# A change to a kernel

A Trainium2 kernel in raw Bass. Each change is traced through the code before it is run; then its result is given, and at the end why.

## The inputs

From the reference program:

~~~python
kernel_name = 'mk_xattn_seq_d2_seqx_r4_2d4f19'
~~~

The reference program's inputs, by name, type and shape:

~~~text
x: float32 [16, 100, 512]
ctx_2048: float32 [16, 361, 512]
mask_Bx1xSxS2_ff0: float32 [16, 1, 100, 361]
mask_BxS2_bf1: bool [16, 361]
L0_xattn_Wq: float32 [512, 512]
L0_xattn_bq: float32 [512]
L0_xattn_Wk: float32 [512, 128]
L0_xattn_bk: float32 [128]
L0_xattn_Wv: float32 [512, 128]
L0_xattn_bv: float32 [128]
L0_xattn_Wo: float32 [512, 512]
L0_xattn_bo: float32 [512]
L0_xattn_gamma: float32 [512]
L0_xattn_beta: float32 [512]
L1_xattn_Wq: float32 [512, 512]
L1_xattn_Wk: float32 [512, 512]
L1_xattn_Wv: float32 [512, 512]
L1_xattn_Wo: float32 [512, 512]
L1_xattn_ln_gamma: float32 [512]
L1_xattn_ln_beta: float32 [512]
L1_xattn_gate: float32 [1]
~~~

## The kernel

This version passes the check below. Parts that the changes do not touch are left out, as marked.

~~~python
from contextlib import ExitStack
import concourse.bass as bass
from concourse import mybir
F32 = mybir.dt.float32
F32R = mybir.dt.float32r
U8 = mybir.dt.uint8
ALU = mybir.AluOpType
ACT = mybir.ActivationFunctionType
P = 128
BIG = 3.0e38
def wait_from(engine, semaphore, count):
    if not isinstance(count, int) or count > 0:
        engine.wait_ge(semaphore, count)
def two_layer_cross_attention(nc, x_rows, x_cols, ctx_rows, ctx_cols, mask0, mask1,
                              wq0, wk0, wv0, wo0, wq1, wk1, wv1, wo1, columns, rows, identity, repeat, out):
    NB, T, D = x_rows.shape
    S = ctx_rows.shape[1]
    C = D // P
    KVH, HD0 = 8, 16
    GR = D // (KVH * HD0)
    HD1 = 32
    SC = 3
    SP = -(-S // SC)
    SE = S + (S & 1)
    SW = 364
    PW = (SC - 1) * SP + P
    NH = 48
    HALF = 8
    NHALF = NH // HALF
    NJ = 4
    NPAIR, L0P = NH // 2, 16
# ... lines 32 to 35 left out
    with ExitStack() as ctx:
        def sb(name, shape, dt=F32):
            return ctx.enter_context(nc.sbuf_tensor(name, shape, dt))
        def sem(name):
            return ctx.enter_context(nc.semaphore(name))
# ... lines 41 to 43 left out
        WO1 = sb("WO1", [P, C, D])
# ... lines 45 to 47 left out
        WV1h, WV1l = sb("WV1h", [P, C, D], F32R), sb("WV1l", [P, C, D], F32R)
# ... lines 49 to 51 left out
        ROWS = sb("ROWS", [P, P + 3 * D + 1])
        BO0, G0, B0 = ROWS[:, P:P + D], ROWS[:, P + D:P + 2 * D], ROWS[:, P + 2 * D:P + 3 * D]
        GT = ROWS[:, P + 3 * D:P + 3 * D + 1]
# ... lines 55 to 57 left out
        AT = sb("AT", [P, C, SW])
        TH, TL = sb("TH", [P, C, SW], F32R), sb("TL", [P, C, SW], F32R)
# ... lines 60 to 68 left out
        K0S = sb("K0S", [P, 4, SW], F32R)
# ... lines 70 to 73 left out
        Q0S = sb("Q0S", [P, 2, 4, GR, T], F32R)
# ... lines 75 to 77 left out
        PT = sb("PT", [P, 2, HALF, SC * T])
        V1_flat = V1[:, :, :].rearrange("p a b -> p (a b)")
        PT_flat = PT[:, :, :, :].rearrange("p a b c -> p (a b c)")
        WV1_AT = HALF * SC * T
# ... lines 82 to 84 left out
        OT = sb("OT", [P, C, T])
        R0, Y = sb("R0", [P, D]), sb("Y", [P, D])
# ... lines 87 to 91 left out
        k_scr = nc.dram_tensor("k_scr", (2, 2, P // 2, SW), F32, kind="Internal").ap()
        k1_scr = nc.dram_tensor("k1_scr", (2, 2, P, 2, SW), F32, kind="Internal").ap()
        q_scr = nc.dram_tensor("q_scr", (2, P, GR * T), F32, kind="Internal").ap()
        SCO = ctx.enter_context(nc.psum_tensor("SCO", [P, 3, 512], F32))
        TP = ctx.enter_context(nc.psum_tensor("TP", [P, 2, 512], F32))
        OA = ctx.enter_context(nc.psum_tensor("OA", [P, 512], F32))
        PJ = ctx.enter_context(nc.psum_tensor("PJ", [P, 2, 512], F32))
        l_k0, l_v0, l_q1, l_v1, l_o = sem("l_k0"), sem("l_v0"), sem("l_q1"), sem("l_v1"), sem("l_o")
        l_k1 = [sem(f"l_k1{c}") for c in range(C)]
        l_sm, l_row, l_rp = sem("l_sm"), sem("l_row"), sem("l_rp")
        l_ct, l_nat, l_xt, l_xn = sem("l_ct"), sem("l_nat"), sem("l_xt"), sem("l_xn")
        l_mk0, l_mk1 = sem("l_mk0"), sem("l_mk1")
        kst, kld, qld = ([sem(f"{n}{par}") for par in range(2)] for n in ("kst", "kld", "qld"))
        k1st, k1ld = ([sem(f"{n}{half}") for half in range(2)] for n in ("k1st", "k1ld"))
        qst, ost, l_id = sem("qst"), sem("ost"), sem("l_id")
        rep_id, rep_mm, rep_act, rep_dve = sem("rep_id"), sem("rep_mm"), sem("rep_act"), sem("rep_dve")
        k0w_h, v0w_h, k1w_h, v1w_h = sem("k0w_h"), sem("v0w_h"), sem("k1w_h"), sem("v1w_h")
        k0w_l, v0w_l, k1w_l, v1w_l, w_q0 = sem("k0w_l"), sem("v0w_l"), sem("k1w_l"), sem("v1w_l"), sem("w_q0")
        gate_t, w_q0b, pad_zero, nat_zero = sem("gate_t"), sem("w_q0b"), sem("pad_zero"), sem("nat_zero")
        wk_g, wk_cm, wk_c, wv_g, wv_cm, wv_c = (sem("wk_g"), sem("wk_cm"), sem("wk_c"), sem("wv_g"), sem("wv_cm"),
                                                sem("wv_c"))
        kb_mm, kb_ev, vb_ev, gb_mm, gb_ev = (sem("kb_mm"), sem("kb_ev"), sem("vb_ev"), sem("gb_mm"),
                                             sem("gb_ev"))
        rs_mm, rs_ev, k1_f, k1_b, y_b = sem("rs_mm"), sem("rs_ev"), sem("k1_f"), sem("k1_b"), sem("y_b")
        pool_zero, q0_zero = sem("pool_zero"), sem("q0_zero")
        ct_h, ct_h2, ct_l, ct_l2, th_free = sem("ct_h"), sem("ct_h2"), sem("ct_l"), sem("ct_l2"), sem("th_free")
        k0_mm, k0_h, k0_l = sem("k0_mm"), sem("k0_h"), sem("k0_l")
# ... lines 119 to 122 left out
        v1_mm, v1_ev = sem("v1_mm"), sem("v1_ev")
        mk1_a, mk1_b = sem("mk1_a"), sem("mk1_b")
        scored, shifted, prob = sem("scored"), sem("shifted"), sem("prob")
        pt_mm, pt_act, pt_dve = sem("pt_mm"), sem("pt_act"), sem("pt_dve")
# ... lines 127 to 131 left out
        q1_mm, q1_h, q1_l, out1_mm, fin = sem("q1_mm"), sem("q1_h"), sem("q1_l"), sem("out1_mm"), sem("fin")
        met_dve, met_pool, met_sp = sem("met_dve"), sem("met_pool"), sem("met_sp")
        def spans(counts):
            ends = {}
            at = 0
            for k in sorted(counts):
                ends[k] = (at, at + counts[k])
                at += counts[k]
            return ends
        K1_CHAIN = 2 * 3 * C - 10
        K1_EARLY = spans({16: 4, 17: 5, 18: 4, 19: 4, 20: 4, 21: 4, 22: 3, 23: 4})
        K1_EARLY = {p: (i + K1_CHAIN, j + K1_CHAIN) for p, (i, j) in K1_EARLY.items()}
        K1_AHEAD = K1_EARLY[23][1]
# ... lines 145 to 151 stand in the diff
        PV1_TAIL = {3: (5, 0, 6)}
        K1_BANK = (0, 1, 0, 1)
        REP_BANK = (SCO[:, 0, 0:C * T], SCO[:, 1, 0:C * T], TP[:, 1, 0:C * T], TP[:, 0, 0:C * T])
# ... lines 155 to 158 left out
        def flat(w):
            return w[:, :, :].rearrange("p c n -> p (c n)")
        block = ctx.enter_context(nc.Block())
        @block.sync
        def _(sp):
            def load_ctx_cols(q):
                sp.dma_start(AT[:, :, 0:S], ctx_cols[q]).then_inc(l_ct, 16)
            def load_ctx_rows(q):
                full = (SC - 1) * SP
# ... lines 168 to 197 stand in the diff
                dst = k1_scr[:, m // 2, :, m % 2, :].rearrange("h p s -> p h s")
                sp.dma_start(dst, K1HL[:, m % 2, :, :].bitcast(F32)).then_inc(k1st[m // 2], 16)
            def load_keys1(b, half):
                sp.wait_ge(k1st[half], 32 * b + 32)
                for term in range(4):
                    src = k1_scr[term % 2, half].rearrange("(j d) m f -> d j (m f)", d=HD1)
                    dst = K1S[32 * term:32 * term + 32, :, 2 * half:2 * half + 2, :].bitcast(F32)
                    sp.dma_start(dst.rearrange("d j m s -> d j (m s)"), src).then_inc(k1ld[half], 16)
            sp.dma_start(COLS[:, :], columns).then_inc(l_sm, 16)
            sp.dma_start(BV0C[:, :], rows[0:P].rearrange("(p o) -> p o", o=1)).then_inc(l_sm, 16)
# ... lines 208 to 212 left out
            sp.dma_start(XT, x_cols[0]).then_inc(l_xt, 16)
            sp.dma_start(V1_flat[:, C * P:2 * C * P], wv0.rearrange("p c n -> p (c n)")).then_inc(l_v0, 16)
# ... lines 215 to 225 stand in the diff
            sp.dma_start(R0[0:T, :], x_rows[0]).then_inc(l_xn, 16)
            sp.wait_ge(wk_c, C)
            sp.dma_start(WQ1[:, :, :], wq1).then_inc(l_o, 16)
            sp.wait_ge(k1w_l, 1)
            for G in range(2):
                for j in range(NJ):
                    ct, jh = 2 * (j % 2) + G, j // 2
                    sp.dma_start(WO0[32 * ct:32 * ct + 32, 2 * jh:2 * jh + 2, :],
                                 wo0[32 * j:32 * j + 32, 2 * G:2 * G + 2, :]).then_inc(l_o, 16)
            sp.wait_ge(wv_c, C)
            sp.dma_start(WO1[:, :, :], wo1).then_inc(l_o, 16)
            def batch(b, first):
# ... lines 238 to 240 left out
                sp.wait_ge(ct_l, b + 1)
# ... lines 242 to 261 left out
                if not first:
# ... lines 263 to 267 left out
                    sp.dma_start(R0[0:T, :], x_rows[b]).then_inc(l_xn, 16)
# ... lines 269 to 276 left out
            sp.wait_ge(scored, NH * (NB - 1) - 8)
            load_keys1(NB - 1, 0)
            store_keys1(NB - 1, 2)
            store_keys1(NB - 1, 3)
            load_keys1(NB - 1, 1)
            sp.wait_ge(fin, NB - 1)
# ... lines 283 to 291 stand in the diff
                pe.matmul(dst, wh, xh, start=start, stop=False)
                pe.matmul(dst, wl, xh, start=False, stop=False)
                return pe.matmul(dst, wh, xl, start=False, stop=stop)
            def mm3_step(term, dst, wh, wl, xh, xl, start, stop):
                w, x = ((wh, xh), (wl, xh), (wh, xl))[term]
                return pe.matmul(dst, w, x, start=start and term == 0, stop=stop and term == 2)
            def keys0(steps=range(3 * C)):
                for i in steps:
# ... lines 300 to 302 left out
                    if i == 3 * C - 1:
                        last.then_inc(k0_mm, 1)
# ... lines 305 to 323 left out
            def score(b, k):
                dst = SCO[0:T, k % 2, 0:SE]
                if k < 32:
                    G, j, gh, gl = head0(k)
                    pe.matmul(dst, Q0S[:, G, j, 2 * gh + gl, :], K0S[:, j, 0:SE],
                              start=True, stop=True).then_inc(scored, 1)
                else:
                    m, j = (k - 32) // 4, k % 4
                    pe.matmul(dst, Q1S[:, j, m, :], K1S[:, j, m, 0:SE], start=True, stop=True).then_inc(scored, 1)
            def transpose_probs(b, p):
                for k in (2 * p, 2 * p + 1):
                    pe.wait_ge(prob, NH * b + k + 1)
                    if k % 2 == 0:
                        wait_from(pe, pt_dve, NPAIR * b + p - 1)
                    else:
                        wait_from(pe, pt_act, NPAIR * b + p)
                    for c in range(SC):
# ... lines 341 to 352 stand in the diff
                        if h < 4:
                            jh, gh = divmod(h, 2)
                            head = 4 * (j % 2) + 2 * jh + j // 2
                            lhs = V0P[0:SP, c, head, (HD0, 0)[gh]:(HD0, 0)[gh] + 32]
                            rhs = PT[0:SP, h % 2, :, c * T:(c + 1) * T].rearrange("p (a j) t -> p a j t", j=NJ)[:, :, j, :]
                            last = pe.matmul(OA[32 * j:32 * j + 32, 0:2 * T], lhs, rhs,
                                             start=gh == 0 and c == 0, stop=gh == 1 and c == SC - 1)
                        else:
                            m = 2 * (h - 4) + ml
                            head = 4 * m + j
                            last = pe.matmul(OA[32 * j:32 * j + 32, m * T:(m + 1) * T],
                                             V1[0:SP, c, head * HD1:(head + 1) * HD1],
                                             PT[0:SP, h % 2, 4 * ml + j, c * T:(c + 1) * T],
# ... lines 366 to 373 stand in the diff
                last.then_inc(sums_t, 1)
            def out0(b):
                for half in range(2):
                    cols = slice(half * (D // 2), (half + 1) * (D // 2))
# ... lines 378 to 380 left out
            def out1(b, steps):
                for i in steps:
                    half, c = divmod(i, C)
                    cols = slice(half * (D // 2), (half + 1) * (D // 2))
                    last = pe.matmul(PJ[0:T, 1, cols], OT[:, c, :], WO1[:, c, cols], start=c == 0, stop=c == C - 1)
                    if i == 2 * C - 1:
                        last.then_inc(out1_mm, 1)
# ... lines 388 to 393 left out
            def keys1(q, i):
                m, c, term = i // (3 * C), i // 3 % C, i % 3
                cols = slice(m * P, (m + 1) * P)
# ... lines 397 to 400 left out
            def repeated_keys(n):
                for i in range(n):
                    pe.matmul(PJ[:, 1, 0:SW], WK1h[:, i % C, 0:P], TH[:, i % C, :], start=True, stop=True)
            V1_BANK = (PJ[0:SP, 0, :], PJ[0:SP, 1, :], PJ[0:SP, 0, :])
            def values1(b, steps):
                for i in steps:
                    s, c, term = i // (3 * C), i // 3 % C, i % 3
                    rows = slice(s * SP, (s + 1) * SP)
                    last = mm3_step(term, V1_BANK[s], TH[:, c, rows], TL[:, c, rows], WV1h[:, c, :], WV1l[:, c, :],
                                    c == 0, c == C - 1)
                    if i % (3 * C) == 3 * C - 1:
                        last.then_inc(v1_mm, 1)
                    elif s == SC - 1 and term == 2:
                        last.then_inc(th_free, 1)
# ... lines 415 to 445 left out
            def first_keys1_steps(p):
                for i in range(*FIRST_K1_STEPS.get(p, (0, 0))):
                    if i == 0:
                        pe.wait_ge(k1w_l, 1)
                    elif i == 6 * C:
                        pe.wait_ge(k1_f, 1)
                    elif i == 9 * C:
                        pe.wait_ge(k1_f, 2)
                    keys1(0, i)
# ... lines 455 to 462 stand in the diff
                            pe.wait_ge(v1w_l, 1)
                    elif i == 3 * C:
                        if first:
                            pe.wait_ge(k1_f, 4)
                        else:
                            pe.wait_ge(fin, b)
                    elif i == 6 * C:
# ... lines 470 to 485 stand in the diff
                    if p in PV1_TAIL and not first:
                        h, i, j = PV1_TAIL[p]
                        out_half(b - 1, h, range(i, j))
                    if p in PV0_PARTS:
                        h, i, j = PV0_PARTS[p]
                        out_half(b, h, range(i, j))
                        if p == 12:
                            sums_transposed(b, 0)
                    if p == 4 and not first:
                        pe.wait_ge(k1_f, 4 * b + 4)
                        sums_transposed(b - 1, 2)
                    if first:
# ... lines 498 to 504 stand in the diff
                    elif first and p == 1:
                        pe.wait_ge(wv_c, C)
                        rstd_rows(0)
                    elif first and p == 2:
                        pe.wait_ge(v0_ev, 1)
                        pe.wait_ge(kb_ev, 1)
# ... lines 511 to 518 left out
                    elif not first:
                        transpose_probs(b - 1, NPAIR - 2 + p)
                if more:
                    pe.wait_ge(l_xt, 16 * b + 32)
# ... lines 523 to 549 stand in the diff
                    pe.wait_ge(rep_id, 1)
                out0(b)
                if more:
                    pe.wait_ge(ct_h2, b + 2)
                    pe.wait_ge(ct_l, b + 2)
                    keys0(range(6, 12))
                    pe.wait_ge(q0_l, 4 * b + 8)
                    values0()
                    pe.wait_ge(v1_ev, 3 * b + 3)
# ... lines 559 to 565 stand in the diff
                    last = pe.transpose(SCO[:, c // 2 * 2, c * T:(c + 1) * T], Y[0:T, c * P:(c + 1) * P], ident[0:T, 0:T])
                    if c % 2 == 1:
                        last.then_inc(yt_mm, 1)
                if more:
                    for i in range(2, 4):
# ... lines 571 to 577 stand in the diff
                        if m == 0 and c == 2:
                            pe.wait_ge(yt_ev, 2 * b + 2)
# ... lines 580 to 591 left out
                for j in range(NJ):
                    r = slice(32 * j, 32 * j + 32)
                    for hl in range(2):
                        last = pe.matmul(REP_BANK[j], RP[r, hl, :], QHL[r, hl, :, :].rearrange("p m t -> p (m t)"),
                                         start=hl == 0, stop=hl == 1)
                    last.then_inc(rep_mm, 1)
                if more:
                    for i in range(10, K1_CHAIN):
                        if i == 3 * C:
# ... lines 601 to 607 stand in the diff
                        pe.wait_ge(k1ld[0], 64 * b + 64)
                    elif p == 17:
                        pe.wait_ge(rep_act, 2 * b + 2)
                    elif p == 20:
# ... lines 612 to 645 left out
                out_half(b, 4, range(6))
            batch(0, True, True)
# ... lines 648 to 661 stand in the diff
                dve.wait_ge(l_ct, 16 * q + 16)
                dve.tensor_copy(TH[:, c, :], AT[:, c, :]).then_inc(ct_h, 1)
                dve.wait_ge(ct_h, 2 * q + c + 1)
                dve.tensor_tensor(TL[:, c, :], AT[:, c, :], TH[:, c, :].bitcast(F32), ALU.subtract).then_inc(ct_l2, 1)
            def split_ctx_high(q):
                dve.wait_ge(l_ct, 16 * q + 16)
                dve.tensor_copy(TH[:, 2:4, :], AT[:, 2:4, :]).then_inc(ct_h2, 1)
            def keys0_low(q):
                dve.wait_ge(k0_h, q + 1)
                dve.scalar_tensor_tensor(out=KHL[:, 1, :], in0=SCO[:, 1, 0:SW], scalar=BK0[:, 0:1],
                                         in1=KHL[:, 0, :].bitcast(F32), op0=ALU.add, op1=ALU.subtract)\
                    .then_inc(k0_l, 1)
# ... lines 674 to 689 left out
            def keys1_scaled(b, m):
                dve.wait_ge(k1_mm, 4 * b + m + 1)
                wait_from(dve, k1_l, 4 * b + m)
                if m == 0:
                    dve.wait_ge(v0_tr, b + 1)
                    dve.wait_ge(rs_ev, b + 1)
                dve.tensor_tensor(K1F[:, :], PJ[:, K1_BANK[m], 0:SW], RSB[:, :], ALU.mult).then_inc(k1_f, 1)
# ... lines 697 to 703 left out
            def probs_out(b, p):
                k = 2 * p + 1
                dve.wait_ge(pt_mm, NH * b + k + 1)
                h = p // 4
                if p == 4 and b == 0:
                    dve.wait_ge(v1w_l, 1)
                if p % 4 == 0:
                    wait_from(dve, pv, NHALF * b + h - 1)
                dve.tensor_copy(PT[0:SP, h % 2, 2 * (p % 4) + 1, :], turned(k)[0:SP, 0:SC * T]).then_inc(pt_dve, 1)
            def repeat_sums(b, u):
                dve.wait_ge(prob, NH * b + 16 * u + 16)
                wait_from(dve, sums_x, 3 * b + u)
                dve.reciprocal(RSM[0:T, :], SM[0:T, 16 * u:16 * u + 16]).then_inc(rcp, 1)
                if u == 1:
                    return
                wait_from(dve, attn, 3 * b + u)
                dve.wait_ge(rcp, 3 * b + u + 1)
                sums = RSM[0:T, :]
                if u < 2:
                    src = sums.rearrange("p (a g j) -> p g j a", a=2, g=2).unsqueeze(4).to_broadcast([T, 2, NJ, 2, HD0])
                    dve.tensor_copy(SX[0:T, 0:2, :].rearrange("p g (j a d) -> p g j a d", j=NJ, a=2), src)\
                        .then_inc(sums_x, 1)
                else:
                    src = sums.unsqueeze(2).to_broadcast([T, 16, HD1])
                    dve.tensor_copy(SX[0:T, :, :].rearrange("p m (j d) -> p (m j) d", j=NJ), src).then_inc(sums_x, 1)
            def unit_outputs(b, u):
# ... lines 730 to 732 left out
                dst = OT[:, 2 * u:2 * u + 2, :] if u < 2 else OT[:, :, :]
                dve.tensor_tensor(dst.rearrange("p c t -> p (c t)"), OA[:, 0:n], RI[:, 0:n], ALU.mult)\
                    .then_inc(attn, 1)
            def result(b):
                dve.wait_ge(gate_t, 1)
                dve.wait_ge(out1_mm, b + 1)
                dve.wait_ge(y_b, b + 1)
                dve.scalar_tensor_tensor(out=R0[0:T, :], in0=PJ[0:T, 1, :], scalar=GT[0:T, 0:1], in1=Y[0:T, :],
                                         op0=ALU.mult, op1=ALU.add).then_inc(fin, 1)
            dve.memset(AT[:, :, S:SW], 0.0).then_inc(pad_zero, 1)
            dve.memset(V1[:, SC - 1, :], 0.0).then_inc(nat_zero, 1)
            dve.memset(RSB[:, :], 1.0).then_inc(pad_zero, 1)
            dve.memset(Q0S[64:128, 0, :, :, :].bitcast(F32), 0.0).then_inc(q0_zero, 1)
            dve.memset(Q0S[0:64, 1, :, :, :].bitcast(F32), 0.0).then_inc(q0_zero, 1)
            dve.wait_ge(pad_zero, 2)
# ... lines 748 to 757 stand in the diff
            for c in range(C):
# ... lines 759 to 770 stand in the diff
            queries0_low(0)
            for s in range(SC):
# ... lines 773 to 777 left out
            for c in range(C):
                dve.scalar_tensor_tensor(out=WV1_raw[:, c, :], in0=OA[:, :], scalar=-1.0 / D,
                                         in1=WO1[:, c, :], op0=ALU.mult, op1=ALU.add)\
                    .then_inc(wv_c, 1)
            dve.wait_ge(pool_zero, 3)
# ... lines 783 to 790 stand in the diff
                        keys1_scaled(b, 2)
                    elif not first and p == 5:
# ... lines 793 to 799 left out
                    if first and p == 5:
                        dve.wait_ge(l_row, 16)
# ... lines 802 to 817 left out
                    if more and p == 13:
                        ctx_mean(b + 1)
                probs_out(b, 13)
# ... lines 821 to 828 stand in the diff
                        dve.wait_ge(th_free, 3 * b + c + 1)
                        split_ctx(b + 1, c)
                unit_outputs(b, 1)
                if more:
                    queries0_low(b + 1)
                dve.wait_ge(xb, b + 1)
                for half in range(2):
                    cols = slice(half * (D // 2), (half + 1) * (D // 2))
                    dve.wait_ge(out0_mm, 2 * b + half + 1)
                    dve.tensor_tensor(R0[0:T, cols], SCO[0:T, 2 - 2 * half, cols], R0[0:T, cols], ALU.add).then_inc(res, 1)
                    dve.wait_ge(res, 2 * b + half + 1)
                    dve.bn_stats(YST[0:T, half, :], R0[0:T, cols]).then_inc(y_st, 1)
# ... lines 841 to 848 left out
                for half in range(2):
                    cols = slice(half * (D // 2), (half + 1) * (D // 2))
# ... lines 851 to 853 left out
                for half in range(2):
                    cols = slice(half * (D // 2), (half + 1) * (D // 2))
# ... lines 856 to 868 left out
                for p in range(L0P, NPAIR):
# ... lines 870 to 874 left out
                    elif more and p == 20:
                        keys1_scaled(b + 1, 1)
                    shift(b, 2 * p + 1)
            batch(0, True, True)
            for b in range(1, NB - 1):
# ... lines 880 to 890 stand in the diff
                act.wait_ge(k0_mm, q + 1)
                wait_from(act, k1st[1], 32 * q)
                act.activation(KHL[:, 0, :], SCO[:, 1, 0:SW], ACT.Identity, bias=BK0[:, 0:1]).then_inc(k0_h, 1)
            def values0_copied(q, bank=PJ[:, 1, :]):
# ... lines 895 to 897 left out
                act.activation(V0T[:, :], bank[:, 0:SC * SP], ACT.Identity, bias=BV0C[:, 0:1]).then_inc(v0_t, 1)
# ... lines 899 to 913 left out
            def probs_out(b, p):
                k = 2 * p
                act.wait_ge(pt_mm, NH * b + k + 1)
                h = p // 4
                if p == 4 and b == 0:
                    act.wait_ge(v1w_l, 1)
                if p % 4 == 0:
                    wait_from(act, pv, NHALF * b + h - 1)
                act.activation(PT[0:SP, h % 2, 2 * (p % 4), :], turned(k)[0:SP, 0:SC * T], ACT.Copy).then_inc(pt_act, 1)
            def repeat_sums(b):
                act.wait_ge(attn, 3 * b + 1)
                act.wait_ge(rcp, 3 * b + 2)
# ... lines 926 to 934 stand in the diff
                act.activation(V1[0:SP, s, :], bank, ACT.Copy, scale=CRS[0:SP, s:s + 1]).then_inc(v1_ev, 1)
            def keys1_high(b, m, first):
                act.wait_ge(k1_b, 4 * b + m + 1)
                if m >= 2:
                    act.wait_ge(k1st[0], 32 * b + 32)
                elif not first:
                    act.wait_ge(k1st[1], 32 * b)
                if m == 1:
                    for par in range(2):
                        act.wait_ge(kst[par], 16 * b + 16)
                act.activation(K1HL[:, m % 2, 0, :], K1F[:, :], ACT.Copy).then_inc(k1_h, 1)
            def rstd_out(q):
                act.wait_ge(rs_mm, q + 1)
                wait_from(act, k1_f, 4 * q)
                act.activation(RSB[:, 0:SC * SP], OA[:, 0:SC * SP], ACT.Copy).then_inc(rs_ev, 1)
            act.wait_ge(l_sm, 32)
            for c in range(C):
                act.wait_ge(l_k1[c], 16)
                act.activation(WQ1[:, c, :], WK1_raw[:, c, :], ACT.Copy, scale=G1[:, c:c + 1])\
                    .then_inc(wk_g, 1)
# ... lines 955 to 960 stand in the diff
            act.activation(KB[:, :], TP[:, 1, 0:C], ACT.Copy).then_inc(kb_ev, 1)
            act.wait_ge(l_v0, 16)
            act.activation(flat(WV0h), V1_flat[:, C * P:2 * C * P], ACT.Copy).then_inc(v0w_h, 1)
# ... lines 964 to 966 left out
            act.activation(flat(WK1h), flat(WK1_raw), ACT.Copy).then_inc(k1w_h, 1)
            queries0_high(0)
            act.wait_ge(l_v1, 16)
            for c in range(C):
                act.activation(WO1[:, c, :], WV1_raw[:, c, :], ACT.Copy, scale=G1[:, c:c + 1])\
                    .then_inc(wv_g, 1)
# ... lines 973 to 978 stand in the diff
                        unit_sums(b - 1, 2, C * T)
                    if p > 0:
# ... lines 981 to 989 left out
                    if p == 13:
                        unit_sums(b, 0, 2 * T)
                    if first and p == 1:
                        act.wait_ge(pool_zero, 3)
                        values0_out(0, SCO[:, 2, :])
# ... lines 995 to 1008 stand in the diff
                        keys1_high(b, 3, first)
                    if p == 12:
# ... lines 1011 to 1033 stand in the diff
                    .then_inc(q1_h, 1)
                if more:
                    values0_out(b + 1)
# ... lines 1037 to 1042 left out
                for p in range(L0P + 1, NPAIR):
# ... lines 1044 to 1053 left out
                    if first and p == 21:
                        act.wait_ge(gb_mm, 1)
                        act.activation(GB[:, :], OA[:, :], ACT.Copy, scale=GT[:, 0:1]).then_inc(gb_ev, 1)
            batch(0, True, True)
            for b in range(1, NB - 1):
# ... lines 1059 to 1067 stand in the diff
            def split_ctx_low(q):
                pool.wait_ge(ct_h2, q + 1)
                pool.tensor_tensor(TL[:, 2:4, :], AT[:, 2:4, :], TH[:, 2:4, :].bitcast(F32), ALU.subtract)\
                    .then_inc(ct_l, 1)
            def ctx_rstd(q):
                pool.wait_ge(c_mv, 3 * q + 3)
                pool.sem_inc(met_pool, 1)
                pool.tensor_scalar(CVE[0:SP, :], CMV[0:SP, :, 1], EPS1, None, ALU.add).then_inc(c_ve, 1)
                pool.wait_ge(c_ve, q + 1)
                pool.tensor_tensor(CRS[0:SP, :], CVE[0:SP, :], mhalf[0:SP, :], ALU.pow).then_inc(c_rs, 1)
            def keys1_low(b, m):
                pool.wait_ge(k1_f, 4 * b + m + 1)
                pool.tensor_tensor(K1F[:, :], K1F[:, :], KB[:, m:m + 1].to_broadcast([P, SW]), ALU.add)\
                    .then_inc(k1_b, 1)
                pool.wait_ge(k1_h, 4 * b + m + 1)
                pool.tensor_tensor(K1HL[:, m % 2, 1, :], K1F[:, :], K1HL[:, m % 2, 0, :].bitcast(F32),
# ... lines 1084 to 1098 stand in the diff
                keys1_low(b, 2)
                pool.wait_ge(l_mk1, 16 * b + 16)
                wait_from(pool, shifted, NH * b)
                pool.sem_inc(met_pool, 1)
                pool.tensor_scalar(MK1[0:T, :], MU[0:T, :], -1.0, BIG, ALU.add, ALU.mult).then_inc(mk1_a, 1)
                pool.wait_ge(mk1_a, b + 1)
                pool.sem_inc(met_pool, 1)
                pool.tensor_scalar(MK1[0:T, :], MK1[0:T, :], BIG, None, ALU.mult).then_inc(mk1_b, 1)
                keys1_low(b, 3)
                pool.wait_ge(l_xn, 16 * b + 16)
                pool.tensor_tensor(R0[0:T, :], R0[0:T, :], BO0[0:T, :], ALU.add).then_inc(xb, 1)
                if more:
                    split_ctx_low(b + 1)
                    pool.wait_ge(v1_ev, 3 * b + 3)
# ... lines 1113 to 1125 left out
def kernel(**inputs):
# ... lines 1127 to 1130 left out
    D, C, KVH, HD, GR = 512, 4, 8, 16, 4
# ... lines 1132 to 1167 left out
~~~

## The check

Each version is built for the chip and then run in the instruction-level simulator with its race detector on. The run must end, and the outputs must be finite and agree with the reference within bounds. A version can fail by a data race, a semaphore race, a deadlock, NaN or inf, wrong values, a read of memory that it has not written, or a refusal by the build. The simulator fills memory that was never written with NaN and refuses most reads of bytes that still belong to an earlier tile.

## Change 1, to the kernel above

~~~diff
--- before.py
+++ after.py
@@ -145,7 +145,8 @@
         K1_LATE = spans({0: 2})
         K1_STEPS = {p: (i + K1_AHEAD, j + K1_AHEAD) for p, (i, j) in K1_LATE.items()}
         V1_STEPS = spans({1: 3, 2: 3, 4: 3, 5: 3, 10: 4, 11: 4, 12: 2, 13: 5, 14: 5, 15: 4})
-        FIRST_K1_STEPS = spans({0: 4, 1: 6, 2: 7, 3: 7, 4: 7, 5: 5, 6: 6, 7: 6})
+        LAST_V1_STEPS = spans({1: 3, 2: 3, 4: 3, 5: 3, 10: 2, 11: 2, 12: 2, 13: 2, 14: 2, 15: 2, 16: 12})
+        FIRST_K1_STEPS = spans({-1: 8, 0: 4, 1: 4, 2: 4, 3: 4, 4: 6, 5: 6, 6: 6, 7: 6})
         FIRST_V1_STEPS = spans({8: 4, 9: 4, 10: 4, 11: 6, 12: 6, 13: 4, 14: 4, 15: 4})
         OUT1_STEPS = {6: (0, 3), 7: (3, 6), 8: (6, 8)}
         PV0_PARTS = {9: (0, 0, 3), 12: (1, 0, 3)}
@@ -168,30 +169,38 @@
                 sp.dma_start(NAT[0:SP, 0:SC - 1, :],
                              ctx_rows[q, 0:full, :].rearrange("(c p) d -> p c d", p=SP)).then_inc(l_nat, 16)
                 sp.dma_start(NAT[0:S - full, SC - 1, :], ctx_rows[q, full:S, :]).then_inc(l_nat, 16)
-            def spread_heads0(q):
+            def store_queries0(q):
                 sp.wait_ge(q0_h, 4 * q + 4)
                 sp.wait_ge(q0_l, 4 * q + 4)
                 sp.dma_start(q_scr.rearrange("h p t -> p h t"),
                              QHL[:, :, :, :].bitcast(F32).rearrange("p h g t -> p h (g t)")).then_inc(qst, 16)
+            def store_keys0(q):
                 sp.wait_ge(k0_h, q + 1)
                 sp.wait_ge(k0_l, q + 1)
                 for par in range(2):
                     sp.dma_start(k_scr[par].rearrange("h p s -> p h s"), KHL[64 * par:64 * par + 64, :, :].bitcast(F32))\
                         .then_inc(kst[par], 16)
+            def load_queries0(q, par):
                 sp.wait_ge(qst, 16 * q + 16)
+                for hl in range(2):
+                    src = q_scr[hl, 64 * par:64 * par + 64, :].rearrange("(d i) t -> d (i t)", i=4)
+                    for copy in range(2):
+                        at = 64 * par + 32 * hl + 16 * copy
+                        dst = Q0S[at:at + 16, par, :, :, :].bitcast(F32).rearrange("d i g t -> d (i g t)")
+                        sp.dma_start(dst, src).then_inc(qld[par], 16)
+            def load_keys0(q, par):
+                sp.wait_ge(kst[par], 16 * q + 16)
+                src = k_scr[par].rearrange("a (d i) s -> (a d) (i s)", i=4)
+                for copy in range(2):
+                    at = 64 * par + 32 * copy
+                    dst = K0S[at:at + 32, :, :].bitcast(F32).rearrange("d i s -> d (i s)")
+                    sp.dma_start(dst, src).then_inc(kld[par], 16)
+            def spread_heads0(q):
+                store_queries0(q)
+                store_keys0(q)
                 for par in range(2):
-                    for hl in range(2):
-                        src = q_scr[hl, 64 * par:64 * par + 64, :].rearrange("(d i) t -> d (i t)", i=4)
-                        for copy in range(2):
-                            at = 64 * par + 32 * hl + 16 * copy
-                            dst = Q0S[at:at + 16, par, :, :, :].bitcast(F32).rearrange("d i g t -> d (i g t)")
-                            sp.dma_start(dst, src).then_inc(qld[par], 16)
-                    sp.wait_ge(kst[par], 16 * q + 16)
-                    src = k_scr[par].rearrange("a (d i) s -> (a d) (i s)", i=4)
-                    for copy in range(2):
-                        at = 64 * par + 32 * copy
-                        dst = K0S[at:at + 32, :, :].bitcast(F32).rearrange("d i s -> d (i s)")
-                        sp.dma_start(dst, src).then_inc(kld[par], 16)
+                    load_queries0(q, par)
+                    load_keys0(q, par)
             def store_keys1(b, m):
                 sp.wait_ge(k1_h, 4 * b + m + 1)
                 sp.wait_ge(k1_l, 4 * b + m + 1)
@@ -215,11 +224,16 @@
             sp.dma_start(PT_flat[:, WV1_AT:WV1_AT + C * D], wv1.rearrange("p c n -> p (c n)")).then_inc(l_v1, 16)
             sp.dma_start(ident[:, :], identity).then_inc(l_id, 16)
             sp.dma_start(MK0[0:T, :], mask0[0]).then_inc(l_mk0, 16)
+            store_keys0(0)
             sp.wait_ge(k0w_l, 1)
             sp.wait_ge(v0w_l, 1)
             sp.wait_ge(nat_zero, 1)
             load_ctx_rows(0)
-            spread_heads0(0)
+            for par in range(2):
+                load_keys0(0, par)
+            store_queries0(0)
+            for par in range(2):
+                load_queries0(0, par)
             sp.dma_start(ROWS[:, :], rows.partition_broadcast(P)).then_inc(l_row, 16)
             sp.dma_start(SX[:, 0:2, :], repeat).then_inc(l_rp, 16)
             sp.dma_start(MU[0:T, :], mask1[0].partition_broadcast(T)).then_inc(l_mk1, 16)
@@ -283,9 +297,11 @@
             sp.dma_start(out[NB - 2], R0[0:T, :]).then_inc(ost, 16)
             sp.wait_ge(ost, 16 * (NB - 1))
             sp.dma_start(R0[0:T, :], x_rows[NB - 1]).then_inc(l_xn, 16)
-            sp.wait_ge(fin, NB)
-            sp.dma_start(out[NB - 1], R0[0:T, :]).then_inc(ost, 16)
-            sp.wait_ge(ost, 16 * NB)
+            for half in range(2):
+                cols = slice(half * (D // 2), (half + 1) * (D // 2))
+                sp.wait_ge(fin, NB + half)
+                sp.dma_start(out[NB - 1][:, cols], R0[0:T, cols]).then_inc(ost, 16)
+            sp.wait_ge(ost, 16 * NB + 16)
         @block.tensor
         def _(pe):
             def mm3(dst, wh, wl, xh, xl, start, stop):
@@ -341,12 +357,12 @@
                         last = pe.transpose(turned(k)[:, c * T:(c + 1) * T], PR[0:T, k % NPR, c * SP:c * SP + P],
                                             ident[0:T, 0:T])
                     last.then_inc(pt_mm, 1)
-            def out_half(b, h, parts):
+            def out_half(b, h, parts, pairs=0):
                 for part in parts:
                     ml, c = divmod(part, SC)
-                    if part == 0:
-                        pe.wait_ge(pt_act, NPAIR * b + 4 * h + 4)
-                        pe.wait_ge(pt_dve, NPAIR * b + 4 * h + 4)
+                    if part == 0 or pairs and part == 3:
+                        pe.wait_ge(pt_act, NPAIR * b + 4 * h + (pairs or 4))
+                        pe.wait_ge(pt_dve, NPAIR * b + 4 * h + (pairs or 4))
                         if h % 2 == 0:
                             wait_from(pe, attn, 3 * b + h // 2)
                     for j in range(NJ):
@@ -366,8 +382,8 @@
                                              start=c == 0, stop=c == SC - 1)
                     if part == (2 if h < 4 else 5):
                         last.then_inc(pv, 1)
-            def sums_transposed(b, u):
-                dst = OA[:, 2 * T:4 * T] if u < 2 else PJ[:, 1, :]
+            def sums_transposed(b, u, at=None):
+                dst = at if at is not None else OA[:, 2 * T:4 * T] if u < 2 else PJ[:, 1, :]
                 pe.wait_ge(sums_x, 3 * b + u + 1)
                 for m in range(2 if u < 2 else C):
                     last = pe.transpose(dst[:, m * T:(m + 1) * T], SX[0:T, m, :], ident[0:T, 0:T])
@@ -455,8 +471,8 @@
             def keys1_steps(b, p):
                 for i in range(*K1_STEPS.get(p, (0, 0))):
                     keys1(b, i)
-            def values1_steps(b, first, p):
-                for i in range(*(FIRST_V1_STEPS if first else V1_STEPS).get(p, (0, 0))):
+            def values1_steps(b, first, p, more=True):
+                for i in range(*(FIRST_V1_STEPS if first else V1_STEPS if more else LAST_V1_STEPS).get(p, (0, 0))):
                     if i == 0:
                         pe.wait_ge(k1_f, 4 * b + 3)
                         if first:
@@ -470,16 +486,18 @@
                         pe.wait_ge(v1_ev, 3 * b + 1)
                     values1(b, (i,))
             def batch(b, first, more):
+                if first:
+                    first_keys1_steps(-1)
                 for p in range(L0P):
                     if p == 0:
-                        for G in range(2):
-                            pe.wait_ge(kld[G], 32 * b + 32)
-                            pe.wait_ge(qld[G], 64 * b + 64)
                         if first:
                             pe.wait_ge(q0_zero, 2)
                         else:
                             pe.wait_ge(v0_ev, b + 1)
                     for k in (2 * p, 2 * p + 1):
+                        if p == 0:
+                            pe.wait_ge(kld[k], 32 * b + 32)
+                            pe.wait_ge(qld[k], 64 * b + 64)
                         if k >= 2 or not first:
                             pe.wait_ge(shifted, NH * b + k - 1)
                         score(b, k)
@@ -498,7 +516,7 @@
                         first_keys1_steps(p)
                     else:
                         keys1_steps(b, p)
-                    values1_steps(b, first, p)
+                    values1_steps(b, first, p, more)
                     if first and p == 0:
                         pe.wait_ge(l_id, 16)
                         values0_transposed(0, SCO[:, 2, :])
@@ -523,27 +541,29 @@
                     pe.wait_ge(v1_ev, 3 * b + 2)
                     queries0(range(4))
                 else:
-                    pe.wait_ge(v1_ev, 3 * b + 2)
-                    repeated_keys(4)
+                    out_half(b, 2, range(3))
                 transpose_probs(b, 14)
                 if more:
                     queries0(range(4, 10))
                 else:
-                    repeated_keys(6)
+                    pe.wait_ge(v1_ev, 3 * b + 2)
+                    repeated_keys(2)
                 transpose_probs(b, 15)
                 if more:
                     queries0(range(10, 16))
+                    out_half(b, 2, range(3))
+                    out_half(b, 3, range(3))
+                    sums_transposed(b, 1)
                 else:
-                    repeated_keys(6)
-                out_half(b, 2, range(3))
-                out_half(b, 3, range(3))
-                sums_transposed(b, 1)
+                    repeated_keys(1)
+                    sums_transposed(b, 1, PJ[:, 0, :])
+                    out_half(b, 3, range(3))
                 if more:
                     pe.wait_ge(shifted, NH * b + 32)
                     pe.wait_ge(ct_l2, 2 * b + 4)
                     keys0(range(6))
                 else:
-                    repeated_keys(6)
+                    repeated_keys(2)
                 pe.wait_ge(attn, 3 * b + 2)
                 if first:
                     pe.wait_ge(l_o, 160)
@@ -559,7 +579,8 @@
                     for i in range(2):
                         keys1(b + 1, i)
                 else:
-                    repeated_keys(18)
+                    values1_steps(b, first, 16, more)
+                    repeated_keys(3)
                 for c in range(C):
                     if c % 2 == 0:
                         pe.wait_ge(y_ok, 2 * b + c // 2 + 1)
@@ -571,7 +592,7 @@
                         keys1(b + 1, i)
                     pe.wait_ge(k0_l, b + 2)
                 else:
-                    repeated_keys(3)
+                    repeated_keys(2)
                 pe.wait_ge(yt_ev, 2 * b + 1)
                 for m in range(C):
                     for c in range(C):
@@ -601,7 +622,7 @@
                             pe.wait_ge(v0_ev, b + 2)
                         keys1(b + 1, i)
                 else:
-                    repeated_keys(6)
+                    repeated_keys(3)
                 for p in range(L0P, NPAIR):
                     if p == 16:
                         pe.wait_ge(rep_act, 2 * b + 1)
@@ -648,14 +669,18 @@
             for b in range(1, NB - 1):
                 batch(b, False, True)
             batch(NB - 1, False, False)
-            for p in (NPAIR - 2, NPAIR - 1):
-                repeated_keys(4)
-                transpose_probs(NB - 1, p)
-            repeated_keys(4)
-            out_half(NB - 1, 5, range(6))
+            transpose_probs(NB - 1, NPAIR - 2)
+            out_half(NB - 1, 5, range(3), 2)
+            transpose_probs(NB - 1, NPAIR - 1)
+            repeated_keys(2)
             sums_transposed(NB - 1, 2)
+            out_half(NB - 1, 5, range(3, 6), 4)
             pe.wait_ge(attn, 3 * NB)
-            out1(NB - 1, range(2 * C))
+            for half in range(2):
+                cols = slice(half * (D // 2), (half + 1) * (D // 2))
+                for c in range(C):
+                    last = pe.matmul(PJ[0:T, half, cols], OT[:, c, :], WO1[:, c, cols], start=c == 0, stop=c == C - 1)
+                last.then_inc(out1_mm, 1)
         @block.vector
         def _(dve):
             def split_ctx(q, c):
@@ -748,10 +773,12 @@
             dve.wait_ge(k0w_h, 1)
             dve.tensor_tensor(flat(WK0l), V1_flat[:, 0:C * P], flat(WK0h).bitcast(F32), ALU.subtract)\
                 .then_inc(k0w_l, 1)
-            dve.wait_ge(l_ct, 16)
             split_ctx_high(0)
             for c in range(2):
-                split_ctx(0, c)
+                dve.wait_ge(ct_h, c + 1)
+                dve.tensor_tensor(TL[:, c, :], AT[:, c, :], TH[:, c, :].bitcast(F32), ALU.subtract).then_inc(ct_l2, 1)
+            dve.wait_ge(ct_h2, 1)
+            dve.tensor_tensor(TL[:, 2:4, :], AT[:, 2:4, :], TH[:, 2:4, :].bitcast(F32), ALU.subtract).then_inc(ct_l, 1)
             dve.wait_ge(kb_mm, 1)
             dve.wait_ge(wk_cm, 1)
             dve.wait_ge(wk_g, C)
@@ -759,12 +786,12 @@
                 dve.scalar_tensor_tensor(out=WK1_raw[:, c, :], in0=PJ[:, 0, :], scalar=-1.0 / D,
                                          in1=WQ1[:, c, :], op0=ALU.mult, op1=ALU.add)\
                     .then_inc(wk_c, 1)
+            dve.wait_ge(l_sm, 32)
+            dve.wait_ge(k0_mm, 1)
+            keys0_low(0)
             dve.wait_ge(v0w_h, 1)
             dve.tensor_tensor(flat(WV0l), V1_flat[:, C * P:2 * C * P], flat(WV0h).bitcast(F32), ALU.subtract)\
                 .then_inc(v0w_l, 1)
-            dve.wait_ge(l_sm, 32)
-            dve.wait_ge(k0_mm, 1)
-            keys0_low(0)
             dve.wait_ge(k1w_h, 1)
             dve.tensor_tensor(flat(WK1l), flat(WK1_raw), flat(WK1h).bitcast(F32), ALU.subtract)\
                 .then_inc(k1w_l, 1)
@@ -783,8 +810,8 @@
             def batch(b, first, more):
                 dve.wait_ge(l_mk0, 16 * b + 16)
                 for p in range(L0P):
-                    if first and p in (4, 6, 8, 10):
-                        keys1_scaled(b, p // 2 - 2)
+                    if first and p in (3, 5, 7, 9):
+                        keys1_scaled(b, (p - 3) // 2)
                     for k in (2 * p, 2 * p + 1):
                         shift(b, k)
                     if not first and p == 0:
@@ -821,8 +848,12 @@
                 if more:
                     dve.wait_ge(v1_mm, 3 * b + 3)
                     split_ctx_high(b + 1)
-                probs_out(b, 14)
-                repeat_sums(b, 1)
+                if more:
+                    probs_out(b, 14)
+                    repeat_sums(b, 1)
+                else:
+                    repeat_sums(b, 1)
+                    probs_out(b, 14)
                 probs_out(b, 15)
                 if more:
                     for c in range(2):
@@ -880,11 +911,16 @@
                 batch(b, False, True)
             batch(NB - 1, False, False)
             probs_out(NB - 1, NPAIR - 3)
+            repeat_sums(NB - 1, 2)
             probs_out(NB - 1, NPAIR - 2)
-            repeat_sums(NB - 1, 2)
             probs_out(NB - 1, NPAIR - 1)
             unit_outputs(NB - 1, 2)
-            result(NB - 1)
+            for half in range(2):
+                cols = slice(half * (D // 2), (half + 1) * (D // 2))
+                dve.wait_ge(out1_mm, NB + half)
+                dve.wait_ge(y_b, NB)
+                dve.scalar_tensor_tensor(out=R0[0:T, cols], in0=PJ[0:T, half, cols], scalar=GT[0:T, 0:1], in1=Y[0:T, cols],
+                                         op0=ALU.mult, op1=ALU.add).then_inc(fin, 1)
         @block.scalar
         def _(act):
             def keys0_high(q):
@@ -926,9 +962,9 @@
                 src = RSM[0:T, :].rearrange("p (a g j) -> p g j a", a=2, g=2).unsqueeze(4).to_broadcast([T, 2, NJ, 2, HD0])
                 act.activation(SX[0:T, 0:2, :].rearrange("p g (j a d) -> p g j a d", j=NJ, a=2), src, ACT.Copy)\
                     .then_inc(sums_x, 1)
-            def unit_sums(b, u, width):
+            def unit_sums(b, u, width, at=None):
                 act.wait_ge(sums_t, 3 * b + u + 1)
-                src = OA[:, 2 * T:4 * T] if u < 2 else PJ[:, 1, 0:C * T]
+                src = at if at is not None else OA[:, 2 * T:4 * T] if u < 2 else PJ[:, 1, 0:C * T]
                 act.activation(RI[:, 0:width], src, ACT.Copy).then_inc(inv, 1)
             def values1(b, s, bank):
                 act.wait_ge(v1_mm, 3 * b + s + 1)
@@ -955,6 +991,10 @@
             act.wait_ge(l_k0, 16)
             act.activation(flat(WK0h), V1_flat[:, 0:C * P], ACT.Copy).then_inc(k0w_h, 1)
             act.activation(BQ0, BQ0, ACT.Copy, scale=SCALE0).then_inc(w_q0b, 1)
+            act.wait_ge(l_ct, 16)
+            act.wait_ge(pad_zero, 1)
+            for c in range(2):
+                act.activation(TH[:, c, :], AT[:, c, :], ACT.Copy).then_inc(ct_h, 1)
             act.wait_ge(l_q1, 16)
             act.activation(WQ0[:, :, :], WQ0[:, :, :], ACT.Copy, scale=SCALE0).then_inc(w_q0, 1)
             act.wait_ge(kb_mm, 1)
@@ -973,6 +1013,8 @@
             act.wait_ge(kb_mm, 2)
             act.activation(VBC[:, :], TP[:, 0, 0:C], ACT.Copy).then_inc(vb_ev, 1)
             values0_copied(0, SCO[:, 2, :])
+            act.wait_ge(wv_c, C)
+            act.activation(flat(WV1h), PT_flat[:, WV1_AT:WV1_AT + C * D], ACT.Copy).then_inc(v1w_h, 1)
             def batch(b, first, more):
                 for p in range(L0P + 1):
                     if p == 5 and not first:
@@ -995,14 +1037,11 @@
                     elif first and p == 2:
                         act.wait_ge(pad_zero, 2)
                         rstd_out(0)
-                    elif first and p == 6:
+                    elif first and p == 5:
                         act.wait_ge(l_row, 16)
                         act.activation(GT, GT, ACT.Tanh).then_inc(gate_t, 1)
-                    elif first and p == 3:
-                        act.wait_ge(wv_c, C)
-                        act.activation(flat(WV1h), PT_flat[:, WV1_AT:WV1_AT + C * D], ACT.Copy).then_inc(v1w_h, 1)
-                    elif first and p in (5, 7, 9, 11):
-                        keys1_high(b, (p - 5) // 2, first)
+                    elif first and p in (4, 6, 8, 10):
+                        keys1_high(b, (p - 4) // 2, first)
                     elif not first and p == 2:
                         keys1_high(b, 2, first)
                     elif not first and p == 8:
@@ -1011,23 +1050,30 @@
                         if more:
                             act.wait_ge(c_st, 3 * b + 6)
                         values1(b, 0, PJ[0:SP, 0, :])
-                    elif p == 14:
+                    elif p == 14 and more:
                         values1(b, 1, PJ[0:SP, 1, :])
+                if not more:
+                    values1(b, 1, PJ[0:SP, 1, :])
                 probs_out(b, 14)
-                values1(b, 2, PJ[0:SP, 0, :])
+                if more:
+                    values1(b, 2, PJ[0:SP, 0, :])
                 repeat_sums(b)
                 probs_out(b, 15)
                 if more:
                     queries0_high(b + 1)
-                unit_sums(b, 1, 2 * T)
-                if more:
+                if more:
+                    unit_sums(b, 1, 2 * T)
                     keys0_high(b + 1)
+                else:
+                    unit_sums(b, 1, 2 * T, PJ[:, 0, 0:2 * T])
                 for half in range(2):
                     act.wait_ge(yt_mm, 2 * b + half + 1)
                     act.activation(YT[:, 2 * half:2 * half + 2, :].rearrange("p c t -> p (c t)"),
                                    SCO[:, 2 * half, 2 * half * T:2 * half * T + 2 * T], ACT.Copy).then_inc(yt_ev, 1)
                 if more:
                     values0_copied(b + 1)
+                else:
+                    values1(b, 2, PJ[0:SP, 0, :])
                 act.wait_ge(q1_mm, b + 1)
                 act.wait_ge(qst, 16 * b + (32 if more else 16))
                 act.activation(QHL[:, 0, :, :].rearrange("p m t -> p (m t)"), SCO[:, 1, 0:C * T], ACT.Copy)\
@@ -1059,9 +1105,10 @@
                 batch(b, False, True)
             batch(NB - 1, False, False)
             exps(NB - 1, NH - 2)
+            probs_out(NB - 1, NPAIR - 3)
             exps(NB - 1, NH - 1)
-            for p in range(NPAIR - 3, NPAIR):
-                probs_out(NB - 1, p)
+            probs_out(NB - 1, NPAIR - 2)
+            probs_out(NB - 1, NPAIR - 1)
             unit_sums(NB - 1, 2, C * T)
         @block.gpsimd
         def _(pool):
@@ -1084,15 +1131,14 @@
                                    ALU.subtract).then_inc(k1_l, 1)
             pool.memset(V0P[:, :, :, :], 0.0).then_inc(pool_zero, 1)
             pool.memset(mhalf[:, :], -0.5).then_inc(pool_zero, 1)
-            split_ctx_low(0)
             pool.memset(PR[:, :, :], 0.0).then_inc(pool_zero, 1)
             pool.wait_ge(pool_zero, 3)
             ctx_rstd(0)
-            pool.wait_ge(kb_ev, 1)
-            pool.wait_ge(l_row, 16)
             pool.wait_ge(v1w_h, 1)
             pool.tensor_tensor(flat(WV1l), PT_flat[:, WV1_AT:WV1_AT + C * D], flat(WV1h).bitcast(F32), ALU.subtract)\
                 .then_inc(v1w_l, 1)
+            pool.wait_ge(kb_ev, 1)
+            pool.wait_ge(l_row, 16)
             keys1_low(0, 0)
             keys1_low(0, 1)
             def batch(b, more):
~~~

### Trace

1. Hunks in order.
   - Schedules: `LAST_V1_STEPS` added; `FIRST_K1_STEPS` gains key -1.
   - SP: `spread_heads0` split into store and load parts (`q_scr`, `k_scr`, `Q0S`, `K0S`, `qst`, `kst`, `qld`, `kld`). The prologue reorders them, and the last output goes out in halves (`fin`, `ost`).
   - PE: `out_half` gets `pairs`, `sums_transposed` gets `at`, `values1_steps` gets `more`. Key steps run before the first batch, and the `kld`/`qld` waits become per score. The last batch's filler, `OA`, `PJ` and `out1_mm` orders change.
   - DVE: the first ctx split now takes its high part from ACT and does `ct_l` itself; `keys0_low(0)` and `keys1_scaled` are earlier; the tail is reordered and the result is halved.
   - ACT: writes `TH` c=0,1, makes `WV1h` before the batch, moves `keys1_high`, `values1` and `unit_sums`, and interleaves the tail.
   - Pool: loses `split_ctx_low(0)`; `WV1l` moves earlier.

2. Counts. `LAST_V1_STEPS`: 4×3 + 6×2 + 12 = 36 = SC·3·C. `FIRST_K1_STEPS`: 8 + 4×4 + 4×6 = 48 = C·3·C. `K1_STEPS` is untouched. Every step is issued once.

3. Can the early key chain deadlock? The ends are 8, 12, 16, 20, 24, 30, 36, 42, 48.
   - Step 24 opens p=4 and waits `k1_f` 1. DVE issues `keys1_scaled(0,0)` at p=3, before shift 6. PE's score 7 needs `shifted` 6, which shifts 0..5 supply, so steps 20..23 are reachable.
   - Step 36 opens p=6 and waits `k1_f` 2, from DVE p=5. That needs `k1_l` 1, hence `k1_h` 1 from ACT at p=4. Nothing there depends on a later PE step.
   - m=2 ends at step 35 (PE p=5, DVE p=7) and m=3 at step 47 (PE p=7, DVE p=9). The chain advances.

4. Do key steps -1 overwrite `PJ` bank 0 while DVE's `wk_c` instructions read it? `first_keys1_steps` at i==0 has `pe.wait_ge(k1w_l, 1)`. That increment follows `k1w_h`, which is made from the finished `WK1_raw`. The bank is free.

5. First ctx split. ACT waits `l_ct` 16 and `pad_zero` 1, and the `AT` tail memset is the first `pad_zero` increment on DVE. ACT increments `ct_h` to 2; DVE waits 1, then 2, before reading `TH`. DVE waits `ct_h2` 1 before `TL[:, 2:4]`, and its `ct_l` stands for Pool's. For q=1, DVE's own `ct_h` increments come after it waited for 2, and Pool's `ct_l` comes after `ct_h2` 2. No increments mix.

6. `WV1h` moved up: ACT waits `wv_c` C, which DVE produces before its batch. PE's score 2 needs `shifted` 1, which DVE gives only after `wv_c`, so the `wv_cm` producer must precede it. That producer is left out and is not guessed at. Pool's `v1w_h` wait precedes `keys1_low(0,0)` and needs nothing from it.

7. The waits before scores. The removed lines waited for both G before any score:
   `pe.wait_ge(kld[G], 32 * b + 32)` and `pe.wait_ge(qld[G], 64 * b + 64)`.
   Now k=0 waits only `kld[0]` and `qld[0]`, and k=1 waits index 1. What does score 0 read?
   `pe.matmul(dst, Q0S[:, G, j, 2 * gh + gl, :], K0S[:, j, 0:SE]`: both operands span all 128 partitions.
   Who writes `K0S`? `load_keys0(q, par)` has `at = 64 * par + 32 * copy` and writes 32 partitions. So par 0 fills 0..63 under `kld[0]`, and par 1 fills 64..127 under `kld[1]`. Score 0 therefore reads `K0S[64:128, j]` without the `kld[1]` wait.

8. Does another line order it? `Q0S[64:128, 0]` is zeroed and is not a load target of par 0, so the unwanted half is multiplied by zero. That protects the value only when the keys are finite, and it does not remove the read.
   - Batch 0: SP issues both key loads before the query loads, so `qld[0]` 64 comes from DMAs issued later on the same queue. The Trainium skill's DMA page says two DMAs through the same engine are not ordered and that completion is not FIFO per issuing engine. For batch 0, whether `qld[0]` 64 covers the par 1 key loads is left open. The remaining waits, `q0_zero` 2 and the earlier `k1w_l`, do not cover them.
   - Middle batch b=1: `spread_heads0` issues queries 0, keys 0, queries 1, keys 1. `kld[0]` 64 and `qld[0]` 128 can be met before the par 1 key loads are even issued. The other waits are `v0_ev` b+1 and `shifted` NH·b-1, neither of which involves `kld[1]`. Score (1,0) reads partitions 64..127 while the two par 1 loads may write them. The last batch has the same shape.
   - `kst[1]` covers only the store to `k_scr`, and the printed ACT waits on `kst` say nothing about the load. The other side, the DMA write against score 0's read, has no wait either.
   The overlap at j is real because each load writes all four i slices. This is an unordered read against a DMA write.

9. If the par 1 load lagged in batch 0, the bytes would be unwritten. With both key loads issued ahead of the query store, reload and its roughly 2 µs completions, they have most likely landed. The missing order remains for b≥1.

10. Last batch, `PJ` and `OA`. Bank 1: values s=1 (steps 12..23) end at p=15, and filler starts after `v1_ev` 3b+2. Bank 0: the read of s=0 is covered by `v1_ev` 3b+2, so `sums_transposed(b, 1, PJ[:, 0, :])` finds it free. s=2 starts after `attn` 3b+2, which follows `unit_sums` reading the bank. `out_half(b, 2)` has the `attn` 3b+1 wait through `h % 2 == 0`. These close.

11. Tail. `out_half(NB-1, 5, range(3), 2)` waits for 22 pairs, and part 3 waits for 24. The loop that replaces `out1` writes `PJ` banks 0 and 1 after `attn` 3·NB. The result waits `out1_mm` NB+half and the output waits `fin` NB+half; `ost` ends at 16·NB+16. Each half is ordered.

12. Ranking: the only open fault is score 0 against the par 1 load of `K0S[64:128]`. It is likely present in every batch, and plainest for b≥1. The race detector is expected to report it before any value goes wrong.

Verdict before the run: it fails with a data race (chance of passing: 10 in 100).

### Result

The version failed with a data race.

~~~text
RaceCondition: Single-core race (core 0)
READ(K0S) without proper synchronization with prior op WRITE(K0S) that updates kld1 to 48, but this READ only waited on kld1 >= 32. The prior op is SDMA packets on HWDGE queue of SP (qSPDynamicHW) engines 0,1,2,3,4,5,6,7,8,9,10,11,12,13,14,15 (#76 on engine 0).
Prior Instruction I-167 :  SP DMACopy wait:S[kst1]>=32 out=[dt.float32@K0S_set+93184:[[1456, 32], [1, 1456]]] in=[dt.float32@k_scr_set+46592:[[1456, 32], [1, 1456]]] queue=qSPDynamicHW mode=Copy oob_is_err=True cce_op=AluOpType.bypass single_packet=False ant_dge_precooked=True  update:S[kld1]+=16
Current Instruction I-1871 :  PE Matmult wait:S[shifted]>=47 out=[dt.float32@SCO_set:[[1536, 100], [1, 362]]] in=[dt.float32r@K0S_set:[[1456, 128], [1, 362]], dt.float32r@Q0S_set:[[3200, 128], [1, 100]]] start_tensor_calc=True stop_tensor_calc=True tile_size=(128, 128) tile_position=(0, 0)  update:S[scored]++1
~~~

## Trying a fix

Steps 7 and 8 found this. The message's PE read waits `shifted` 47, score 0 of b=1; PE had only `kld1` 32 from batch 0, while I-167 raises it to 48. Score 0 needs both key loads, 64 at b=1; `qld[k]` can stay per score.

~~~diff
--- before.py
+++ after.py
@@ -491,4 +491,6 @@
                 for p in range(L0P):
                     if p == 0:
+                        for G in range(2):
+                            pe.wait_ge(kld[G], 32 * b + 32)
                         if first:
                             pe.wait_ge(q0_zero, 2)
@@ -497,5 +499,4 @@
                     for k in (2 * p, 2 * p + 1):
                         if p == 0:
-                            pe.wait_ge(kld[k], 32 * b + 32)
                             pe.wait_ge(qld[k], 64 * b + 64)
                         if k >= 2 or not first:
~~~

Both halves of `K0S` are now ordered before score 0 in every batch, while each query half is still awaited separately. No load depends on that score, so no deadlock arises. The remaining risk is a fault hidden later: in the last batch `sums_transposed` precedes the final `out_half`, so `inv` no longer implies `pv`, and `unit_outputs` likely waits for `pv` in left-out lines. That leaves a good chance. Chance of passing: 77 in 100.

The patched version passed the check.

The run confirms that ordering both key loads before score 0 removes the race; the patched version was not run on a chip. It cures the fault and keeps `qld[k]` per score, which rests on the left-out `head0`. It gives up starting score 0 before the par 1 keys land. `spread_heads0` issues those loads last.

## Why change 1 failed

A read of bytes that a DMA writes must be ordered after that DMA's completion, as a wait for its full completion count does, on every partition the read covers. The rule comes from the message and from the Trainium skill's DMA page. Before the change, the loop over G waited for both `kld` semaphores ahead of any score of the batch, and that protected the full-height read.

On a chip the order is missing too. The extra rows should meet the zeroed half of `Q0S`, so finite old or new keys in batch 1 should leave the score unchanged. That case was not run on a chip.

The trace in hindsight. The forecast was right, and by the real cause: for batch 1 the deciding steps 7 and 8 hold. The message confirms the b = 1 case. It does not confirm "present in every batch": the reported pair is in batch 1, and score 0 of batch 0 had run before it with no report, so for batch 0 the claim does not hold in the checker. The trace took G = 0 for score 0 while `head0` is left out; the message bears it out for batch 1, since it prints `Q0S_set` with no offset and G = 1 would start 1600 elements into the row. Step 6 left the `wv_cm` producer open. The patched version passed with all the remaining changes, which settles for the checker the doubts of steps 3 to 6, 10 and 11. The trace named no second fault, and the run showed none.

To carry over. When a wait on several loads is split so that each use waits for its own part, compare the full partition range each matmul reads with the range each load writes. Zeros in the other operand do not remove the read.
